# A change to a kernel

A Trainium2 kernel in raw Bass. Each change is traced through the code before it is run; then its result is given, and at the end why.

## The inputs

The reference program's inputs, by name, type and shape:

~~~text
L0_attn_x: float32 [4, 1024, 256]
L0_attn_in_proj_w: float32 [2176, 256]
L0_attn_conv_w: float32 [1024, 1, 4]
L0_attn_conv_b: float32 [1024]
L0_attn_A_param: float32 [16, 64, 64]
L0_attn_ln_w: float32 [1024]
L0_attn_ln_b: float32 [1024]
L0_attn_out_proj_w: float32 [256, 1024]
L0_ffn_router_weight: float32 [16, 256]
L0_ffn_e_bias: float32 [16]
L0_ffn_gate_w: float32 [16, 128, 256]
L0_ffn_up_w: float32 [16, 128, 256]
L0_ffn_down_w: float32 [16, 256, 128]
L0_ffn_sh_gate_w: float32 [256, 256]
L0_ffn_sh_up_w: float32 [256, 256]
L0_ffn_sh_down_w: float32 [256, 256]
~~~

## The kernel

This version passes the check below. Parts that the changes do not touch are left out, as marked.

~~~python
from contextlib import ExitStack
from dataclasses import dataclass, field
import math
import concourse.bass as bass
from concourse import mybir
P = 128
D = 256
KT = D // P
TOK = 4096
TILE = 512
SUB = TILE // P
NT = TOK // TILE
E = 16
SH = 2
NU = SH + E
GROUPS = 4
EPG = E // GROUPS
NB = TOK // P
GT = (3, 3, 2)
NG = len(GT)
TILE0 = [sum(GT[0:g]) for g in range(NG)]
GB = [SUB * n for n in GT]
GMAX = max(GB)
NP = NB // 2
PAIR0 = [2 * t for t in TILE0]
PAD = E * (P - 1)
BLOCKS = [sum(GB[0:g + 1]) for g in range(NG)]
TILES = -(-((4 * TOK + PAD + (E - 4) * (P - 1)) // P) // 4) * 4
READY = [(4 * P * n - PAD) // P // 4 * 4 for n in BLOCKS[0:-1]] + [TILES]
USED = [-(-((4 * P * n + PAD) // P) // 4) * 4 for n in BLOCKS[0:-1]] + [TILES]
TILE_AT = [0] + READY[0:-1]
RP = [(b - a) // 2 for a, b in zip(TILE_AT, READY)]
# ... lines 33 to 40 stand in the diff
HEAD = 7
START = HEAD - 1
AHEAD = 2
TURN_H = 2
DOWN_ROUTED = 4
DOWN_SHARED = 3
COMBINE = 4
DIRECT = 3
PER = 6
WORDS = [(2 * n + PER - 1) // PER for n in RP]
LOGITS = ((0, 0), (1, 0), (0, 2 * P))
ROUND = 12582912.0
SENTINEL = -3.0e38
TAKEN = -2.0e38
LN_EPS = 1e-5
DI = 1024
CT = DI // P
NST = 64
HALF = P // 2
TAPS = 4
BATCH = 4
PAIRS = DI // 2
COL_Z, COL_BC, COL_CB = DI, 2 * DI, 2 * DI + P
NCOL = 2 * DI + 2 * P
MAX_RATE = 1.25
F32 = mybir.dt.float32
F32R = mybir.dt.float32r
U32 = mybir.dt.uint32
I32 = mybir.dt.int32
ALU = mybir.AluOpType
ACT = mybir.ActivationFunctionType
AX = mybir.AxisListType
def pairs_of_tiles(eng, body):
    for par in range(2):
        body(par, par)
    with eng.Fori(1, NT // 2 - 1) as i:
        for par in range(2):
            body(i * 2 + par, par)
    for par in range(2):
        body(NT - 2 + par, par)
def more(t, ahead):
    return not isinstance(t, int) or t + ahead < NT
def ffn_events(fresh):
    for r in range(0, 6):
        yield "route", r
    for r in range(0, 2 if fresh else 4):
        yield "shared", r
    for r in range(6, 10):
        yield "both", r
    for r in range(10, 12):
        yield "route", r
    if fresh:
        for r in range(2, 4):
            yield "shared", r
    else:
        yield "shared", 4
    for r in range(12, 16):
        yield "route", r
    if fresh:
        yield "shared", 4
    yield "shared", 5
    if fresh:
        for r in (10, 11):
            yield "shared", r
    for g in range(NG):
        for i in range(RP[g]):
            yield "routed", (g, i)
        if g == 0 and not fresh:
            for r in (10, 11):
                yield "shared", r
    for r in (12, 13, 14, 15):
        yield "shared", r
UNITS_OF = {"route": 0, "both": SH, "shared": SH, "routed": 1}
@dataclass
class Slot:
    event: int
    first: bool
    last: bool
    unit: int | None = None
    turns: list = field(default_factory=list)
# ... lines 121 to 149 left out
            self.slots[at].down = yy
            self.of_output.append(slot.unit)
    def turned_in(self, k):
        return max(self.first[k] - AHEAD, 0)
    def routed_before(self, j):
        return sum(kind == "routed" for kind, _, _ in self.units[0:j])
    def of_pair(self, n):
        return [self.of_unit[j] for j, (kind, _, _) in enumerate(self.units) if kind == "routed"][n]
    def combine(self, g, b):
        return self.of_pair(USED[g] // 2 - 1) + DOWN_ROUTED + COMBINE + 8 * b // 5
    def stored_ahead_of(self, g, b):
        late = [n for n in range(sum(RP)) if self.of_pair(n) + DOWN_ROUTED >= self.combine(g, b) + 1]
        return late[0] if late else sum(RP)
class Places:
    def __init__(self, nc, label, base):
        self.nc, self.label, self.end, self.of = nc, label, base, {}
    def put(self, name, shape, dt=F32, at=None):
        start = self.end if at is None else at
        size = (math.prod(shape[1:]) * 4 + 31) // 32 * 32
        if at is None:
            self.end += size
        self.of[name] = start
        return self.nc.alloc_sbuf_tensor_at(f"{self.label}_{name}", shape, dt, offset=start)
def ffn_stage(nc, whole, consts, label, base, banks, src, dst, scratch, w, shared_sems, nth, spots=None):
    ident, upper, ones_m = consts["ident"], consts["upper"], consts["ones"]
    places = Places(nc, label, base)
    def sb(name, shape, dt=F32):
        return places.put(name, shape, dt, spots and spots[name])
    def sem(name):
        if name not in shared_sems:
            shared_sems[name] = whole.enter_context(nc.semaphore(f"ffn_{name}"))
        return shared_sems[name]
    def sems(name, n):
        return [sem(f"{name}{i}") for i in range(n)]
    xT_ps, gu_ps, hT_ps, y_ps = banks
    fresh = nth == 0
    xT_bank = [xT_ps[:, 0], xT_ps[:, 1]] if fresh else [hT_ps[:, 0], xT_ps[:, 1]]
    hT_bank = [hT_ps[:, 0], hT_ps[:, 1]] if fresh else [hT_ps[:, 1], xT_ps[:, 0]]
    LAST = tuple(("shared", r) for r in (12, 13, 14, 15))
    EVENTS = list(ffn_events(fresh))
    OUTPUTS = [(kind, n) for kind, n in EVENTS if kind != "route"]
    def turned(k):
        return xT_bank[k % 2 if fresh or k >= HEAD else 0]
    wgu = sb("wgu", [P, E, KT, 2 * P])
    wd = sb("wd", [P, E, D])
    xq = sb("xq", [P, XQ, SUB, D])
    yo = sb("yo", [P, YO, TILE])
    xn = sb("xn", [P, NB, D])
    xin = sb("xin", [P, NT, SUB, D])
    gbuf = sb("gbuf", [P, GBUF, 4, D])
    xT = sb("xT", [P, 2, TILE])
    sg = sb("sg", [P, 2, 2 * P])
    h = sb("h", [P, 2, 2 * P])
    hT = sb("hT", [P, 4, 2 * P])
    wgu_sh = sb("wgu_sh", [P, SH, KT, 2 * P])
    wd_sh = sb("wd_sh", [P, SH, D])
    blank = gbuf[:, 0]
    score_of = [sb("score0", [P, GMAX * E]), sb("score1", [P, GMAX * E])]
    sc_of = sb("sc", [P, GMAX * E])
    pmax_of = sb("pmax", [P, GMAX * GROUPS * 2])
    pmin_of = sb("pmin", [P, GMAX * GROUPS * 2])
    top1_of = sb("top1", [P, GMAX * GROUPS])
    mid1_of = sb("mid1", [P, GMAX * GROUPS])
    mid2_of = sb("mid2", [P, GMAX * GROUPS])
    gsum_of = sb("gsum", [P, GMAX * GROUPS])
    grank_of = sb("grank", [P, GMAX * GROUPS])
    beats_of = sb("beats", [P, GMAX * GROUPS])
    gmask_of = sb("gmask", [P, GMAX * GROUPS], U32)
    seek_of = sb("seek", [P, GMAX * (E + 4)])
    found_of = sb("found", [P, GMAX * (E + 4)])
    top8_of = sb("top8", [P, GMAX * 8])
    mask_of = sb("mask", [P, GMAX * E])
    wt_of = sb("wt", [P, GMAX * E])
    tsum_of = sb("tsum", [P, GMAX])
    counts_of = sb("counts", [P, 2 * GMAX * E])
    tot_of = sb("tot", [P, GMAX * E])
    run_of = sb("run", [P, GMAX * E])
    s8_of = sb("s8", [P, GMAX * 8])
    si_of = sb("si", [P, 3 * GMAX * 4], I32)
    wr = sb("wr", [P, KT, E])
# ... lines 230 to 236 stand in the diff
    rstd = sb("rstd", [P, NT, SUB])
    nbias = sb("nbias", [P, NT, SUB])
    bounds = sb("bounds", [P, NG * 2 * E])
    sign = sb("sign", [P, NG * 2 * E])
    sizes = sb("sizes", [P, 2 * E])
    starts = sb("starts", [P, 2 * E])
    open_at, open_end, space, rest_of, limit, jump, leap = (sb(n, [P, E]) for n in
                                                            "open_at open_end space rest_of limit jump leap".split())
    seg_long, seg_short = sb("seg_long", [P, E, GB[0]]), sb("seg_short", [P, E, GB[2]])
    seg = [seg_long, seg_long, seg_short]
    rows = [sb(f"rows{g}", [P, GB[g], 4], U32) for g in range(NG)]
    w4 = [sb(f"w4_{g}", [P, GB[g], 4]) for g in range(NG)]
    e_of = sb("e_of", [P, 1])
    words = [sb(f"words{g}", [1, WORDS[g]], I32) for g in range(NG)]
    small_in = sem("small_in")
    w_in = sems("w_in", len(PIECES_W))
    init_done = sem("init_done")
    filled = sems("filled", NG)
    x_in = sems("x_in", NT)
    q_in = sems("q_in", XQ)
    var_ready = sem("var_ready")
    rstd_ready = sem("rstd_ready")
    nbias_ready = sem("nbias_ready")
    xn_ready = sem("xn_ready")
    xT_in_psum = sem("xT_in_psum")
    xT_ready = sem("xT_ready")
    logits_in_psum = sem("logits_in_psum")
    score_ready = sem("score_ready")
    mask_ready = sem("mask_ready")
    counts_in_psum = sem("counts_in_psum")
    counts_copied = sem("counts_copied")
    rows_ready = sem("rows_ready")
    weights_ready = sem("weights_ready")
    e_ready = sem("e_ready")
    words_in_psum = sem("words_in_psum")
    words_ready = sem("words_ready")
    scattered = sems("scattered", NG)
    slot_done = sem("slot_done")
    silu_done = sem("silu_done")
    gated = sem("gated")
    hT_copied = sem("hT_copied")
    part_out = sem("part_out")
    y_out = sem("y_out")
    yo_stored = sems("yo_stored", YO)
    gathered = sems("gathered", GBUF)
    combined = sem("combined")
    stored = sems("stored", NT)
    chain = sem("chain")
    xg, yg = scratch["xg"], scratch["yg"]
    src_v = src.rearrange("(t p s) d -> t p s d", p=P, s=SUB)
    dst_v = dst.rearrange("(t p s) d -> t p s d", p=P, s=SUB)
    xg_v, yg_v = (a.rearrange("(q p s) d -> q p s d", p=P, s=SUB) for a in (xg, yg))
    at_event = {e: k for k, e in enumerate(EVENTS)}
    FILL = [0] + [n // 4 for n in USED]
    FINAL = [("shared", 14), ("shared", 15)]
    ROUTES = [(k, n) for k, (kind, n) in enumerate(EVENTS) if kind in ("route", "both")]
    COUNT_AT = [("shared", 0) if fresh else ("route", 5), ("route", 15), ("routed", (0, 5))]
    PACK_AT = [("both", 6) if fresh else ("shared", 3), ("shared", 5) if fresh else ("routed", (0, 1)), ("routed", (0, 11))]
    shifted = DIRECT if fresh else 0
    def group_of_pair(r):
        return max(g for g in range(NG) if PAIR0[g] <= r)
    def routed_before(g):
        return sum(RP[0:g])
    def routed_pair(n):
        g = max(g for g in range(NG) if routed_before(g) <= n)
        return g, n - routed_before(g)
    def outputs_before(kinds, yy):
        return sum(kind in kinds for kind, _ in OUTPUTS[0:yy])
    SLOTS = Slots(EVENTS)
    UNITS = SLOTS.units
    def after_event(k):
        return START if k < START else k + 1
    def sync(sp, other):
        def load_weights(piece):
            a, b = PIECES_W[piece]
            to_gu, to_d = (wgu_sh, wd_sh) if piece == 0 else (wgu[:, a - SH:b - SH], wd[:, a - SH:b - SH])
            sp.dma_start(to_gu.rearrange("p n k c -> p n (k c)"), w["gate_up"][:, a:b, :]).then_inc(w_in[piece], 16)
            sp.dma_start(to_d[:], w["down"][:, a:b, :]).then_inc(w_in[piece], 16)
        def fill(g):
            for q in range(FILL[g], FILL[g + 1]):
                sp.dma_start(xg_v[q], blank).then_inc(filled[g], 16)
        def load_quad(load):
            for g in range(NG):
                if 2 * load == routed_before(g):
                    sp.wait_ge(scattered[g], 16 * 4 * GB[g] * (nth + 1))
            if load >= XQ:
                sp.wait_ge(slot_done, SLOTS.turned_in(at_event["routed", routed_pair(2 * (load - XQ) + 1)]) + 1)
            sp.dma_start(xq[:, load % XQ], xg_v[load]).then_inc(q_in[load % XQ], 16)
        def store_y(n):
            sp.wait_ge(y_out, n + 1)
            sp.dma_start(yg_v[n // 2][:, 2 * (n % 2):2 * (n % 2) + 2, :],
                         yo[:, n % YO, :].rearrange("p (s d) -> p s d", s=2)).then_inc(yo_stored[n % YO], 16)
        def store_tile(t):
            sp.wait_ge(combined, SUB * (t + 1))
            sp.dma_start(dst_v[t], xin[:, t]).then_inc(stored[t], 16)
        sp.dma_start(wr[:], w["router"]).then_inc(small_in, 16)
        sp.dma_start(bias[:], w["e_bias"].partition_broadcast(P)).then_inc(small_in, 16)
        def load_tiles(ts):
            for t in ts:
                sp.dma_start(xin[:, t], src_v[t]).then_inc(x_in[t], 16)
        if fresh:
            load_tiles(range(NT))
            load_weights(0)
        else:
            load_tiles(range(4))
            load_weights(0)
            yield
            load_tiles(range(4, NT - 1))
            yield
            load_tiles((NT - 1,))
        next(other, None)
        if fresh:
            sp.wait_ge(init_done, 5)
            fill(0)
        for piece in range(1, len(PIECES_W)):
            load_weights(piece)
        if fresh:
            fill(1)
            fill(2)
        pairs = sum(RP)
        early = (DOWN_ROUTED + AHEAD) // 2
        for q in range(XQ + early):
            load_quad(q)
        ahead = [SLOTS.stored_ahead_of(group_of_pair(2 * t), SUB * (t + 1) - 1 - 2 * PAIR0[group_of_pair(2 * t)])
                 for t in range(TILE0[NG - 1])]
        for n in range(pairs):
            store_y(n)
            if n % 2 == 0 and XQ + early + n // 2 < pairs // 2:
                load_quad(XQ + early + n // 2)
            for t in range(TILE0[NG - 1]):
                if ahead[t] == n:
                    store_tile(t)
            if n == pairs - 16:
                next(other, None)
        next(other, None)
        for t in range(NT):
            if t >= TILE0[NG - 1] or ahead[t] == pairs:
                store_tile(t)
        for t in range(NT):
            sp.wait_ge(stored[t], 16)
    def gpsimd(pool, other):
        G = nc.gpsimd
        pool.wait_ge(consts["ready"], consts["count"])
        G.memset(half_neg[:], -0.5).then_inc(init_done, 1)
        G.memset(seg_long[:], 1.0).then_inc(init_done, 1)
        G.memset(seg_short[:], 1.0).then_inc(init_done, 1)
        G.memset(sign[:], 1.0).then_inc(init_done, 1)
        pool.wait_ge(init_done, 4)
        if fresh:
            G.memset(blank, 0.0).then_inc(init_done, 1)
        G.memset(seg_long[:, :, 0:1], 0.0).then_inc(init_done, 1)
        G.memset(seg_short[:, :, 0:1], 0.0).then_inc(init_done, 1)
        G.memset(sign[:, E - 1::E], 1.0 - E).then_inc(init_done, 1)
        pool.wait_ge(init_done, 7 + fresh)
        yield
        def rstd_of(t):
            pool.wait_ge(var_ready, t + 1)
# ... lines 394 to 408 stand in the diff
                pool.wait_ge(filled[g], 16 * (FILL[g + 1] - FILL[g]))
            for b in range(GB[g]):
                scatter(g, b)
                if fresh and g == 0 and b < 4:
                    rstd_of(4 + b)
                if not fresh and g == 0 and b in (1, 2, 4, 6):
                    rstd_of({1: 4, 2: 5, 4: 6, 6: 7}[b])
        def gather_group(g):
            upto = USED[g] // 2
            for s in range(YO):
                pool.wait_ge(yo_stored[s], 16 * len(range(s, upto, YO)))
            for b in range(GB[g]):
# ... lines 421 to 433 stand in the diff
            for t in range(4):
                rstd_of(t)
        else:
            for t in range(4):
                rstd_of(t)
                yield
        next(other, None)
        scatter_group(0)
        next(other, None)
        scatter_group(1)
        scatter_group(2)
        next(other, None)
        gather_group(0)
        gather_group(1)
        next(other, None)
        gather_group(2)
    def scalar(act, other):
        A = nc.scalar
        def normalize(t):
            act.wait_ge(x_in[t], 16)
            act.wait_ge(nbias_ready, t + 1 - shifted)
            for s in range(SUB):
                A.activation(xn[:, t * SUB + s, :], xin[:, t, s, :], ACT.Identity, bias=nbias[:, t, s:s + 1],
                             scale=rstd[:, t, s:s + 1]).then_inc(xn_ready, 1)
        def take_xT(k):
            if k <= START:
                act.wait_ge(xT_in_psum, k + 1)
            A.copy(xT[:, k % 2], turned(k)).then_inc(xT_ready, 1)
        def squash(g):
            if g == 0:
                act.wait_ge(logits_in_psum, 2 * GT[0])
            if g == 2:
                act.wait_ge(weights_ready, 1)
            bank, col = LOGITS[g]
            A.activation(score_of[g % 2][:, 0:GB[g] * E], hT_bank[bank][:, col:col + GB[g] * E],
                         ACT.Sigmoid).then_inc(score_ready, 1)
        def silu(j):
            if UNITS[j][0] == "routed":
                A.activation(sg[:, j % 2, :].rearrange("p (s i) -> p s i", s=2),
                             gu_ps[:, j % 2].rearrange("p (s c) -> p s c", s=2)[:, :, 0:P], ACT.Silu).then_inc(silu_done, 1)
            else:
                A.activation(sg[:, j % 2, :], gu_ps[:, j % 2, 0:2 * P], ACT.Silu).then_inc(silu_done, 1)
        def take_y(yy):
            n = SLOTS.routed_before(SLOTS.of_output[yy])
            if n >= YO:
                act.wait_ge(yo_stored[n % YO], 16 * (n // YO))
            A.copy(yo[:, n % YO, :], y_ps[:, yy % 2]).then_inc(y_out, 1)
        if fresh:
            act.wait_ge(init_done, 1)
            A.activation(sg[:, 0, 0:SUB], half_neg[:], ACT.Sigmoid)
            yield
        else:
            normalize(0)
            yield
        take_xT(0)
        yield
        if fresh:
            yield
        for k, (kind, n) in enumerate(EVENTS[0:START]):
            if fresh and n == 5:
                squash(0)
            take_xT(k + 1)
            if not fresh:
                yield
            if not fresh and n == 5:
                squash(0)
                yield
            if fresh and (kind, n) in FIRST_NORMALIZE:
                normalize(FIRST_NORMALIZE[kind, n])
            if n < 2 and not fresh:
                normalize(n + 1)
                yield
            if not fresh and (kind, n) in SECOND_NORMALIZE and n != 1:
                normalize(SECOND_NORMALIZE[kind, n])
        for s, slot in enumerate(SLOTS.slots):
            event = EVENTS[slot.event] if slot.event < len(EVENTS) else None
            if slot.first:
                if event in (("shared", 4), ("routed", (0, 0))):
                    next(other, None)
                if fresh and event in FIRST_NORMALIZE:
# ... lines 514 to 530 left out
    def vector(dve, other):
# ... lines 532 to 607 left out
        def place_bases(g):
# ... lines 609 to 626 left out
            link(V.tensor_tensor_scan(ends, ones_m[:, 0:2 * E], sizes[:],
# ... lines 628 to 725 left out
        def combine(g, b):
# ... lines 727 to 730 left out
            dve.wait_ge(gathered[n % GBUF], 64 * (nth * NB // GBUF + n // GBUF + 1))
# ... lines 732 to 900 left out
    def tensor(pe, other):
# ... lines 902 to 984 left out
        def count(g, k):
# ... lines 986 to 988 left out
            T.matmul(turned(k)[:, n:2 * n], ones_m[:], m, start=True, stop=True).then_inc(counts_in_psum, 1)
# ... lines 990 to 1056 left out
def attn_stage(nc, whole, consts, label, first, banks, src, dst, scratch, w, used):
# ... lines 1058 to 1060 left out
    def sb(name, shape, dt=F32, over=None, skip=0):
        return places.put(name, shape, dt, None if over is None else old[over] + skip)
# ... lines 1063 to 1078 left out
    S = sb("S", [P, DI], F32, "xin", 20 * K)
# ... lines 1080 to 1104 left out
    half_neg = sb("half_neg", [P, SUB])
# ... lines 1106 to 1152 left out
    def sync(sp, after_it):
# ... lines 1154 to 1162 left out
        sp.dma_start(rate[0:HALF, :], w["A"][0, :].rearrange("(n o) -> n o", o=1)).then_inc(s["rate_in"], 16)
        sp.dma_start(rate[HALF:P, :], w["A"][0, :].rearrange("(n o) -> n o", o=1)).then_inc(s["rate_in"], 16)
# ... lines 1165 to 1203 left out
        def tile(t, par):
            if more(t, 2):
                load_x(t + 2)
            for q in range(SUB):
# ... lines 1208 to 1213 left out
                with sp.If(general == 1):
# ... lines 1215 to 1220 left out
                    with sp.Fori(0, PAIRS) as pair:
                        for c in range(2):
                            if c == 0:
                                sp.wait_ge(s["gx_out"], sent)
                            sp.dma_start(gx[c * HALF:(c + 1) * HALF, :],
                                         xg[bass.ds(pair * 2 + c, 1), :].broadcast_to([HALF, P])).then_inc(s["gx_in"], 16)
# ... lines 1227 to 1249 left out
    def gpsimd(pool, after_it):
# ... lines 1251 to 1258 left out
        G = nc.gpsimd
# ... lines 1260 to 1265 left out
        lo, hi = slice(0, HALF), slice(HALF, P)
        kw = dict(channel_multiplier=0, allow_small_or_imprecise_dtypes=True)
        make(G.iota(expo[lo, 0, 0:HALF], [[-1, HALF]], base=HALF // 2, **kw))
        make(G.memset(expo[lo, 0, HALF:P], 0.0))
        make(G.iota(expo[hi, 0, :], [[-1, P]], base=HALF + HALF // 2, **kw))
        make(G.iota(expo[lo, 1, 0:HALF], [[1, HALF]], base=-(HALF // 2), **kw))
        make(G.memset(expo[lo, 1, HALF:P], 0.0))
        make(G.memset(expo[hi, 1, 0:HALF], 0.0))
        make(G.iota(expo[hi, 1, HALF:P], [[1, HALF]], base=-(HALF // 2), **kw))
        make(G.iota(expo[:, 2, :], [[-1, P]], base=P - 1, **kw))
        make(G.iota(expo[:, 3, :], [[1, P]], base=1, **kw))
        make(G.memset(half_neg[:], -0.5))
# ... lines 1278 to 1280 left out
        make(G.affine_select(out=causal[:], in_=causal[:], compare_op=ALU.is_ge, fill=0, base=0, pattern=[[1, P]],
                             channel_multiplier=-1))
        make(G.affine_select(out=pick[:, 0:1], in_=ones[:, 0:1], compare_op=ALU.is_ge, fill=0.0, base=HALF - 1,
                             pattern=[[0, 1]], channel_multiplier=-1))
        make(G.affine_select(out=pick[:, 1:2], in_=ones[:, 0:1], compare_op=ALU.is_ge, fill=0.0, base=-HALF,
                             pattern=[[0, 1]], channel_multiplier=1))
        def rstd_of(t):
            pool.wait_ge(s["var_ready"], t + 1)
            G.tensor_tensor(rstd[:], var[:], half_neg[:], ALU.pow).then_inc(s["rstd_ready"], 1)
# ... lines 1290 to 1341 left out
        def rest_of_S(c):
            with pool.If(general == 0):
                pool.wait_ge(s["S_hi_ready"], c + 1)
                G.tensor_tensor(S_split[0:HALF], S[0:HALF], S_split[0:HALF].bitcast(F32), ALU.subtract).then_inc(s["S_lo_ready"], 1)
        def tile(t, par):
            nx = 1 - par
            for q in range(SUB):
# ... lines 1349 to 1361 left out
                link(G.tensor_tensor(yrstd[:], yvar[:], half_neg[:, 0:1], ALU.pow))
# ... lines 1363 to 1386 left out
    def scalar(act, after_it):
# ... lines 1388 to 1401 left out
        A.mul(tab[0:HALF, 0:2, HALF:P], ones[0:HALF, 0:P].rearrange("p (i t) -> p i t", i=2), 0.0).then_inc(s["init_a"], 1)
        A.mul(tab[HALF:P, 1, 0:HALF], ones[HALF:P, 0:HALF], 0.0).then_inc(s["init_a"], 1)
# ... lines 1404 to 2001 left out
    spots.update(xin=attn["xs"], xn=attn["g"], xT=attn["x_ln"], wgu=attn["win_lo"], wd=attn["win_hi"], xq=attn["m_hi"],
                 yo=attn["c_twice"], gbuf=attn["bo_hi"], sg=attn["xT_lo"] + 4 * K, h=attn["xT_lo"] + 6 * K,
                 hT=attn["xT_hi"] + 4 * K, wgu_sh=attn["tap0"], wd_sh=first["wd_sh"])
# ... lines 2005 to 2057 left out
        at = attn_stage(nc, whole, consts, "at", f1, banks, x1, x2,
                        dict(x_rows=scratch("x_rows", [DI, P]), bc_rows=scratch("bc_rows", [2, P, 2, TILE])), attn_w,
                        [s for name, s in shared_sems.items() if not name.startswith(("scattered", "gathered"))])
# ... lines 2061 to 2119 left out
    args, data = [], {}
# ... lines 2121 to 2127 left out
~~~

## The check

Each version is built for the chip and then run in the instruction-level simulator with its race detector on. The run must end, and the outputs must be finite and agree with the reference within bounds. A version can fail by a data race, a semaphore race, a deadlock, NaN or inf, wrong values, a read of memory that it has not written, or a refusal by the build. The simulator fills memory that was never written with NaN and refuses most reads of bytes that still belong to an earlier tile. The race detector takes semaphore waits and drains, with what follows from them, as order. Queue order serves between TensorE's matmuls and transposes, except in the row-tile case below; on another engine it does not order a compute instruction's write after an earlier compute instruction's read, whatever the distance. It also counts as data races, when nothing orders them, two engines on one PSUM bank and 32-partition quadrant, reads included; two matmuls from different row tiles of one tiling mode into one bank and quadrant; and two Pool instructions in which different Q7 cores both read or both write the same 16 partitions, the cores being counted from each operand's start partition. A wait on an engine's compute instruction covers its earlier compute instructions. Most reads of SBUF or PSUM bytes last written under another tensor's name are refused, padding included.

## Change 1, to the kernel above

~~~diff
--- before.py
+++ after.py
@@ -33,8 +33,7 @@
 XQ = 4
 YO = 4
 GBUF = 4
-REST_SCATTER = (0, 0, 0)
-REST_GATHER = (0, 0, 0)
+RESTS = 2 * NB
 PIECES_W = [(0, SH), (SH, SH + 6), (SH + 6, SH + 11), (SH + 11, NU)]
 FIRST_NORMALIZE = {("route", 5): 3, ("both", 6): 4, ("both", 8): 5, ("shared", 2): 6, ("shared", 3): 7}
 SECOND_NORMALIZE = {("route", 1): 2, ("shared", 2): 3, ("both", 6): 4, ("both", 8): 5, ("route", 10): 6, ("shared", 4): 7}
@@ -230,7 +229,7 @@
     bias = sb("bias", [P, E])
     later = sb("later", [P, GROUPS])
     half_neg = sb("half_neg", [P, SUB])
-    idle = sb("idle", [P, 2 * NB])
+    idle = sb("idle", [P, RESTS])
     bn = sb("bn", [P, SUB, 6])
     mv = sb("mv", [P, NT, SUB, 2])
     var = sb("var", [P, NT, SUB])
@@ -394,15 +393,16 @@
             G.tensor_tensor(rstd[:, t], var[:, t], half_neg[:], ALU.pow).then_inc(rstd_ready, 1)
         rests = [0]
         def rest():
-            G.tensor_tensor(idle[:, rests[0]:rests[0] + 1], ones_m[:, 0:1], half_neg[:, 0:1], ALU.pow)
+            c, p = rests[0] % RESTS, HALF * (rests[0] // RESTS)
+            G.tensor_tensor(idle[p:p + HALF, c:c + 1], ones_m[p:p + HALF, 0:1], half_neg[p:p + HALF, 0:1], ALU.pow)
             rests[0] += 1
         def scatter(g, b):
-            if REST_SCATTER[g] and b and b % REST_SCATTER[g] == 0:
-                rest()
             for k in range(4):
                 G.indirect_dma_start(xg[0:USED[g] * P, :], bass.IndirectOffsetOnAxis(ap=rows[g][:, b, k:k + 1], axis=0),
                                      xn[:, SUB * TILE0[g] + b, :], None, bounds_check=USED[g] * P - 1,
                                      oob_is_err=False).then_inc(scattered[g], 16)
+                if k % 2:
+                    rest()
         def scatter_group(g):
             pool.wait_ge(rows_ready, g + 1)
             if fresh:
@@ -421,13 +421,13 @@
                 n = SUB * TILE0[g] + b
                 if n >= GBUF:
                     pool.wait_ge(combined, n - GBUF + 1)
-                if REST_GATHER[g] and b and b % REST_GATHER[g] == 0:
-                    rest()
                 for k in range(4):
                     G.indirect_dma_start(gbuf[:, n % GBUF, k, :], None, yg[0:USED[g] * P, :],
                                          bass.IndirectOffsetOnAxis(ap=rows[g][:, b, k:k + 1], axis=0),
                                          bounds_check=USED[g] * P - 1,
                                          oob_is_err=False).then_inc(gathered[n % GBUF], 16)
+                    if k % 2:
+                        rest()
                 if g == NG - 1 and b in (2, 3, 4):
                     next(other, None)
         if fresh:
~~~

### Trace

1. Hunks in order.
 - Constants: `REST_SCATTER` and `REST_GATHER`, all zeros, go. `RESTS = 2 * NB` arrives.
 - `idle` becomes `[P, RESTS]`.
 - `rest()` works on a 64-partition half: column `rests[0] % RESTS`, start partition `HALF * (rests[0] // RESTS)`, over `idle`, `ones_m` and `half_neg`.
 - `scatter` calls `rest()` after k = 1 and k = 3.
 - The gather loop does the same. No semaphore, PSUM bank or pool tag changes.

2. Space and names. NB = 4096 / 128 = 32, so RESTS = 64 and `idle` keeps its 256 bytes per partition. Later places do not move. The removed conditions tested zero, so no rest ran before and no wait leaves with them. Printed lines use the old constants nowhere else.

3. Does the index stay inside `idle`? GT is (3, 3, 2), so GB is [12, 12, 8], 32 blocks in all.
 - Scatter calls `rest()` 2 × 32 = 64 times. The first trip has c = 0, p = 0; the 24th block ends at c = 47, p = 0; the last has c = 63, p = 0.
 - Gather adds 64 calls. The first is number 64, with c = 0, p = 64. The last is number 127, with c = 63, p = 64.
 - `rests = [0]` is made afresh by each stage's `gpsimd`. The highest slice is `idle[64:128, 63:64]`. Every rest of a stage has its own cells, so no byte is written twice within a stage.

4. Are the operands legal and written? All three are SBUF slices of 64 partitions starting at 0 or 64, and `pow` on `G.tensor_tensor` is already used by `rstd_of`. `half_neg` is written by `G.memset(half_neg[:], -0.5)` before `pool.wait_ge(init_done, 4)`. `ones_m` is a constant behind `pool.wait_ge(consts["ready"], consts["count"])`. 1 to the power -0.5 is 1, which is finite. Nothing printed reads `idle`. The values therefore cannot reach an output.

5. Could the rests block a semaphore? They neither wait nor increment. The DMA counts stay 4 per block on `scattered[g]` and `gathered[n % GBUF]`. No wait value moves, so a hang or a semaphore race has no source here.

6. Does a scatter-phase rest clash with `rstd_of` of the same stage? In the fresh stage `rstd_of(4 + b)` follows blocks 0 to 3 of group 0. Its operands start at partition 0, so core k serves partitions 16k to 16k+15. A rest with p = 0 uses cores 0 to 3 on partitions 0 to 63, the same cores on the same partitions. Cells of `idle` and `rstd` differ too. No mixing of cores occurs in this phase.

7. What changes at call 64? The operands now start at partition 64. With cores counted from the operand's start, partitions 64 to 79 go to core 0 and 112 to 127 to core 3. A full-height Pool instruction gives the same partitions to cores 4 to 7. The Trainium skill's GPSIMD page states that consecutive Pool instructions are no barrier between the Q7 cores, and that a wait on the producer's completion is needed. The check counts two such instructions as a race even when both only read the shared partitions.

8. Is the step from `rstd_of` to the first p = 64 rest ordered? `rstd_of` increments `rstd_ready`, the normalised rows depend on rstd, and `gather_group` begins with `pool.wait_ge(yo_stored[s], ...)`, which stands far downstream of that work. The backward side has an order.

9. What orders a later full-height Pool instruction after the rests? A rest has no `then_inc`. A wait can cover it only through a later Pool instruction that increments. In the gather loop the later Pool work is the indirect DMAs, whose `gathered` count reports the DMA's landing. The final call, number 127, follows even the last DMA (b = 7, k = 3), so no `gathered` wait can cover it.

10. Which full-height Pool instructions come next? `gather_group` runs `next(other, None)` right after the rest of b = 2, 3, 4 in group 2, so another stage's Pool code can be woven in between rests. The stage after the first one is attention. Its printed Pool code has `G.iota(expo[:, 2, :], ...)`, `G.memset(half_neg[:], -0.5)`, `affine_select` over whole tiles, and `rstd_of` with `rstd[:]`, `var[:]`, `half_neg[:]`. Each uses cores 4 to 7 on partitions 64 to 127, where the rest uses cores 0 to 3.

11. Could `make` close this? Its body is left out, as are the yields. The existing sequence already mixes `expo[hi, ...]` with `expo[:, 2, :]`, so some wait must stand between those.
 - If `make` waits for the preceding `make`, that count was issued before any rest that fell in between, and the rest stays uncovered.
 - If it waits after its own instruction, the first instruction after a rest still has no wait behind the rest.
 - Only a half-height first instruction such as `expo[lo, 0, 0:HALF]`, with its own wait, would cover the preceding rests before a full-height one comes.
 - That saves one resume point, not the others, and the resume points are not visible.

12. What of attention's `rstd_of`? It waits on `var_ready`, an increment from another engine about loaded data. That depends on `combined` and stored tiles, hence on gathers, not on rest 127. Whether an earlier attention Pool increment stands between cannot be read.

13. Is the second stage's reuse of `idle` and `half_neg` a concern? The attention stage, with its many Pool handshakes, lies between, so the first stage's rests are long finished by any wait on a later Pool increment. At the end of the second stage nothing printed follows the rests.

14. Weighing. Bounds, values, space and semaphores close. The open place is the p = 64 half: unsignalled rests put cores 0 to 3 on partitions 64 to 127 beside full-height Pool work of the next stage. A data race between Pool instructions is the expected first failure. Should it pass, the riskiest access is `half_neg[64:128]` in rest 127.

Verdict before the run: it fails with a data race (chance of passing: 36 in 100).

### Result

The version failed with a data race.

~~~text
RaceCondition: Serialization hazard (Pool instruction with Q7 core 4 reading SBUF partitions 64-79 then Pool instruction with Q7 core 0 reading SBUF partitions 64-79): the earlier instruction completes at semaphore $151 >= 32 and engine Pool has only waited for $151 >= 0 when the current instruction issues; two Q7 cores both reading, or both writing, the same 16 SBUF partitions at the same time can corrupt data and hang the Pool engine (seen on trn2 hardware). Make the Pool engine wait for the earlier instruction's completion before it issues the current one.
Earlier instruction:
I-2512 :  PL DMACopy out=[dt.float32@f1_gbuf_97_set+256:[[4096, 128], [1, 256]]] in=[dt.float32@yg_set:[[256, 8192], [1, 256]], dt.uint32@f1_rows0_150_set+1:[[48, 128], [1, 1]], R[Pool_val_8191_2510]] queue=qPoolDynamic mode=Copy oob_is_err=False cce_op=AluOpType.bypass single_packet=False ant_dge_precooked=False  update:S[ffn_gathered0]+=16
Current instruction:
I-2513 :  PL TensorTensor out=[dt.float32@f1_idle_131_set+4096:[[64, 64], [1, 1]]] in=[dt.float32@ones_set+8192:[[128, 64], [1, 1]], dt.float32@f1_half_neg_130_set+256:[[4, 64], [1, 1]]] op=AluOpType.pow 
~~~

## Trying a fix

I-2512 is the second gather of a block in group 0: it reads offsets `rows0+1` over 128 partitions, so core 4 reads partitions 64-79. It completes at $151 >= 32, and Pool has waited only for 0. I-2513 follows: rest number 64, whose `ones_m` operand starts at partition 64, so core 0 reads 64-79. Step 7 has the core arithmetic, but the trace paired it with compute of the next stage, not with this gather. The line that set it off is `c, p = ...` with `HALF * (rests[0] // RESTS)`. All operands must start at partition 0, where the 64 scatter rests passed. Calls 64 to 127 then rewrite the columns of calls 0 to 63, so a completion wait must separate the two rounds; waiting between them keeps `idle` its size.

~~~diff
--- before.py
+++ after.py
@@ -394,7 +394,9 @@
         rests = [0]
         def rest():
-            c, p = rests[0] % RESTS, HALF * (rests[0] // RESTS)
-            G.tensor_tensor(idle[p:p + HALF, c:c + 1], ones_m[p:p + HALF, 0:1], half_neg[p:p + HALF, 0:1], ALU.pow)
+            c = rests[0] % RESTS
+            done = G.tensor_tensor(idle[0:HALF, c:c + 1], ones_m[0:HALF, 0:1], half_neg[0:HALF, 0:1], ALU.pow)
             rests[0] += 1
+            if rests[0] == RESTS:
+                done.then_inc(init_done, 1)
         def scatter(g, b):
             for k in range(4):
@@ -443,4 +445,5 @@
         scatter_group(1)
         scatter_group(2)
+        pool.wait_ge(init_done, 8 + fresh)
         next(other, None)
         gather_group(0)
~~~

Cores 0 to 3 now serve partitions 0 to 63 in every rest, as in the gathers' offset reads. `init_done` stands at 7 + fresh before the scatters; rest 63 makes it 8 + fresh, and the wait covers rests 0 to 63 before a column is reused. The new increment follows those that `sp` and `act` count. Remaining risks are how left-out code clears `init_done`, and whether attention memory overlays `idle` or `half_neg` while rest 127 is uncovered. Chance of passing: 74 in 100.

The patched version passed the check.

The run confirms that the patched version passes the check; it was not run on a chip. The patch cures the fault and gives up separate cells for all 128 rests and the rests on partitions 64-127. "All operands must start at partition 0" is too strong: the message offers a wait on the earlier instruction. No run tested the `init_done` increment and wait alone, so their need is not proven. Other mends can be read from the printed lines, such as an `idle` of 128 columns with every rest at partition 0.

## Why change 1 failed

The deciding rule, from the message and the check: two Pool instructions may not let different Q7 cores both read, or both write, the same 16 partitions without a wait or an explicit drain, cores counted from each operand's start. That consecutive Pool instructions are no barrier is in the Trainium skill's GPSIMD page.

Before the change no rest ran, since the constants were zero. The hazard is real on trn2: by the message it can corrupt data and hang the Pool engine.

The trace in hindsight. The outcome was right and the core rule too, but the racing partner was the wrong one. Step 7 decided it: it stated the core rule and that reads alone suffice.

Step 8's "The backward side has an order" holds at most for `rstd_of`; as a statement about what precedes call 64 it is false, because an unwaited indirect DMA stands directly before it.

Step 14 is false in placing the expected first failure "beside full-height Pool work of the next stage": the partner was in the same stage and came before the rest. Step 9 saw these DMAs only as completion counts, not as Pool reads of `rows`. Step 10 asks which full-height Pool instructions come next and names only the next stage's, but in the gather loop the next is the gather for k = 2 or that of the next block. Step 5 is false in saying that a hang has no source here, if it is read beyond semaphore counts: by the message this mix of cores can hang the Pool engine.

Steps 10 to 12 rested on left-out yields and `make`; the result does not settle that second fault. The patched version has no rest that starts at partition 64, so that mix of cores is gone from it.

To carry over. When a Pool instruction is added, or moved to a different start partition, recount its cores against its Pool neighbours, including the offset operand an indirect DMA reads, and look for a wait on the earlier one's completion.
